# A change to a kernel

A Trainium2 kernel in raw Bass. Each change is traced through the code before it is run; then its result is given, and at the end why.

## The inputs

From the reference program:

~~~python
kernel_name = 'mk_macaron_d1_jaxref_r8_27e66d'
~~~

The reference program's inputs, by name, type and shape:

~~~text
L0_attn_x: float32 [8, 256, 256]
L0_attn_w_q: float32 [256, 256]
L0_attn_w_k: float32 [256, 256]
L0_attn_w_v: float32 [256, 256]
L0_attn_w_o: float32 [256, 256]
L0_attn_gate: float32 [1]
L0_attn_memories: float32 [4, 256, 256]
L0_attn_memory_norms: float32 [4, 256]
L0_ffn_w_gate: float32 [256, 64]
L0_ffn_w_shared_up: float32 [256, 128]
L0_ffn_w_shared_down: float32 [64, 256]
L0_ffn_w_up: float32 [64, 256, 64]
L0_ffn_w_down: float32 [64, 32, 256]
~~~

## The kernel

This version passes the check below. Parts that the changes do not touch are left out, as marked.

~~~python
from contextlib import ExitStack, contextmanager
import concourse.bass as bass
from concourse import mybir
F32 = mybir.dt.float32
BF16 = mybir.dt.bfloat16
U32 = mybir.dt.uint32
ALU = mybir.AluOpType
ACT = mybir.ActivationFunctionType
AX = mybir.AxisListType
P = 128
B, T, C = 8, 256, 256
N = B * T
NT = N // P
CC = C // P
E, H, HS = 64, 32, 64
# ... lines 16 to 25 stand in the diff
MEM = 4
CLIP = 1e-6
UNITS = 12
Q_SLOTS = (0, 0, 1, 1, 0, 2)
K_SLOTS = (0, 1, 0, 1, 2, 0)
STACK = HD * len(Q_SLOTS)
def need(eng, sem, count):
    if not (isinstance(count, int) and count <= 0):
        eng.wait_ge(sem, count)
class Own:
    def __init__(self, eng, sem):
        self.eng, self.sem, self.base, self.n = eng, sem, 0, 0
    def mark(self, ins):
        ins.then_inc(self.sem, 1)
        self.n += 1
    def settle(self):
        self.eng.wait_ge(self.sem, self.base + self.n)
    def link(self, ins):
        self.mark(ins)
        self.settle()
    @contextmanager
    def loop(self, start, end, per):
        total = self.base + self.n
        with self.eng.Fori(start, end) as i:
            self.base, self.n = i * per + (total - start * per), 0
# ... lines 51 to 57 stand in the diff
            return ctx.enter_context(nc.sbuf_tensor(name, shape, dt))
        def sem(name):
            return ctx.enter_context(nc.semaphore(name))
# ... lines 61 to 68 stand in the diff
        wsd = sb("wsd", [HS, C])
        wup = sb("wup", [P, CC, E, 2 * H])
        wdn = sb("wdn", [P, NG, C])
        X = sb("X", [P, NT, C])
        st = sb("st", [P, NT, 6])
        mean = sb("mean", [P, NT])
# ... lines 75 to 81 stand in the diff
        sh1 = sb("sh1", [P, HS])
        sh = sb("sh", [P, 2, HS])
        shT = sb("shT", [HS, 2, P])
        top8 = sb("top8", [P, 8])
# ... lines 86 to 98 stand in the diff
        hbig = [sb(f"hbig{u}", [P, EG * P]) for u in range(2)]
# ... lines 100 to 106 stand in the diff
        gt = sb("gt", [P, 4])
        mean_w = sb("mean_w", [P, P])
        causal = sb("causal", [P, 4, P], BF16)
        xn = sb("xn", [P, 2, C])
        xT2 = sb("xT2", [P, CC, T])
        qT = sb("qT", [P, CC * T])
        kT = sb("kT", [P, CC * T])
        rest = [sb(f"rest{w}", [P, CC * T]) for w in range(2)]
        part = [sb(f"part{w}", [P, 3, CC * T], BF16) for w in range(2)]
# ... lines 116 to 122 stand in the diff
        sigma = [sb(f"sigma{u}", [P, CC, T]) for u in range(2)]
        raw = sb("raw", [P, 2, MEM])
        rawc = sb("rawc", [P, 2, MEM])
        rel = sb("rel", [P, MEM])
# ... lines 127 to 129 left out
        memo = sb("memo", [P, 2, C])
        negmax = [sb(f"negmax{u}", [P, 4]) for u in range(2)]
        Pr = [sb(f"Pr{u}", [P, 512]) for u in range(2)]
        PT = [sb(f"PT{u}", [P, 512]) for u in range(2)]
        rl = sb("rl", [P, 2, NHEAD])
        mix = sb("mix", [P, 2, C])
        mixT = sb("mixT", [P, CC, T])
        x_loaded, w_loaded = sem("x_loaded"), sem("w_loaded")
        const_set, const_ready = sem("const_set"), sem("const_ready")
        dve_own = sem("dve_own")
# ... lines 140 to 153 stand in the diff
            sem("up_psum"), sem("eg_ready"), sem("h_ready"), sem("hT_psum"), sem("hT_ready"))
        y_psum, ya_ready, yb_ready = sem("y_psum"), sem("ya_ready"), sem("yb_ready")
        acc_set = [sem("acc_set0"), sem("acc_set1")]
        acc_done = [sem("acc_done0"), sem("acc_done1")]
        fin_loaded = [sem(f"fin_loaded{c}") for c in range(4)]
        summed, stored = sem("summed"), sem("stored")
        aw_loaded, gate_exp, gate_ready = sem("aw_loaded"), sem("gate_exp"), sem("gate_ready")
        xn2_ready, xT2_psum, xT2_ready = sem("xn2_ready"), sem("xT2_psum"), sem("xT2_ready")
        q_psum, q_ready, k_psum, k_ready, v_psum, v_ready = (
            sem("q_psum"), sem("q_ready"), sem("k_psum"), sem("k_ready"), sem("v_psum"), sem("v_ready"))
        expq_ready, sigma_ready = sem("expq_ready"), sem("sigma_ready")
        pool_own = sem("pool_own")
        thirds_ready, thirds_stored = sem("thirds_ready"), sem("thirds_stored")
        stacked = [sem("stacked0"), sem("stacked1")]
        raw_psum, raw_ready, rel_psum, rel_ready, wm_ready = (
            sem("raw_psum"), sem("raw_ready"), sem("rel_psum"), sem("rel_ready"), sem("wm_ready"))
        mem_psum, mem_used = sem("mem_psum"), sem("mem_used")
        s_psum, max_ready, p_ready, pt_psum, pt_ready, pv_done = (
            sem("s_psum"), sem("max_ready"), sem("p_ready"), sem("pt_psum"), sem("pt_ready"), sem("pv_done"))
        mix_ready, mixT_psum, mixT_ready, wo_psum, wo_used = (
            sem("mix_ready"), sem("mixT_psum"), sem("mixT_ready"), sem("wo_psum"), sem("wo_used"))
# ... lines 175 to 201 stand in the diff
                    for c in range(3):
# ... lines 203 to 229 stand in the diff
                    tiles = slice(4 * c, 4 * c + 4)
                    sp.dma_start(X[:, tiles, :], acc_t[0][:, tiles, :]).then_inc(fin_loaded[c], 16)
                    sp.dma_start(fin[:, tiles, :], acc_t[1][:, tiles, :]).then_inc(fin_loaded[c], 16)
            def stack(b, u):
                for w, (name, slots) in enumerate(((QS, Q_SLOTS), (KS, K_SLOTS))):
                    sp.wait_ge(thirds_ready, 2 * b + w + 1)
                    if u_first(b):
                        pass
                    else:
                        sp.wait_ge(stacked[u], (b - u) * (8 * 2 * len(Q_SLOTS)))
                    for k in range(3):
                        sp.dma_start(thirds[u, w, k].rearrange("(c p) t -> p c t", p=P),
                                     part[w][:, k, :].rearrange("p (c t) -> p c t", c=CC)).then_inc(thirds_stored, 16)
                    sp.wait_ge(thirds_stored, (2 * b + w + 1) * 48)
                    if not u_first(b):
                        sp.wait_ge(s_psum, (b - 1) * UNITS)
                    for s_, k in enumerate(slots):
                        sp.dma_start(name[u][HD * s_:HD * s_ + HD, :, :],
                                     thirds[u, w, k].rearrange("(h d) t -> d h t", d=HD)).then_inc(stacked[u], 16)
            def u_first(b):
                return isinstance(b, int) and b < 2
# ... lines 251 to 256 stand in the diff
                    attention_()
            for c in range(4):
                sp.wait_ge(summed, NT * (layers - 1) + 4 * c + 4)
                tiles = slice(4 * c, 4 * c + 4)
                sp.dma_start(out_t[:, tiles, :], X[:, tiles, :]).then_inc(stored, 16)
            sp.wait_ge(stored, 64)
# ... lines 263 to 269 stand in the diff
                g.memset(V[u][:], 1.0).then_inc(const_ready, 1)
# ... lines 271 to 281 stand in the diff
            pool.wait_ge(pool_own, 1)
            g.affine_select(out=causal[:], in_=causal[:], compare_op=ALU.is_ge, fill=-1e9, base=0,
                            pattern=[[0, 4], [-1, P]], channel_multiplier=1).then_inc(const_ready, 1)
# ... lines 285 to 319 stand in the diff
                    pool.wait_ge(thirds_stored, b * 96 - 48 + 48 * w)
                base = 1 + 8 * b + 4 * w
                g.tensor_copy(part[w][:, 0, :], src[:]).then_inc(pool_own, 1)
                pool.wait_ge(pool_own, base + 1)
                g.tensor_tensor(rest[w][:], src[:], part[w][:, 0, :], ALU.subtract).then_inc(pool_own, 1)
                pool.wait_ge(pool_own, base + 2)
                g.tensor_copy(part[w][:, 1, :], rest[w][:]).then_inc(pool_own, 1)
                pool.wait_ge(pool_own, base + 3)
                g.tensor_tensor(rest[w][:], rest[w][:], part[w][:, 1, :], ALU.subtract).then_inc(pool_own, 1)
                pool.wait_ge(pool_own, base + 4)
                g.tensor_copy(part[w][:, 2, :], rest[w][:]).then_inc(thirds_ready, 1)
            def attention_():
                pool.wait_ge(var_ready, 2)
                g.tensor_tensor(rstd[:], ve[:], minus_half[:], ALU.pow).then_inc(rstd_ready, 1)
# ... lines 334 to 336 left out
            for f in range(layers):
                moe(f)
                if attention and f == 0:
                    attention_()
        @block.scalar
        def _(act):
            a = nc.scalar
# ... lines 344 to 349 stand in the diff
                    s = 2 * i + u + NT * f
                    act.wait_ge(proj_ready, s + 1)
                    a.activation(en[:, u, :], bank[2 + u][:, HS:2 * HS + E], ACT.Exp, scale=-1.0).then_inc(e_ready, 1)
                def copy_shT(i, u):
                    s = 2 * i + u + NT * f
                    act.wait_ge(shT_psum, s + 1)
                    a.activation(shT[:, u, :], bank[5][0:HS, 0:P], ACT.Copy).then_inc(shT_ready, 1)
                def step(i, u, last=False):
# ... lines 358 to 363 left out
                with act.Fori(0, HALF - 1) as i:
                    step(i, 0)
                    step(i, 1)
# ... lines 367 to 372 stand in the diff
                    act.wait_ge(hT_psum, 2 * i + u + NG * f + 1)
                    a.activation(hT[u][:], bank[4][:], ACT.Copy).then_inc(hT_ready, 1)
                def exp_up(i, u):
                    act.wait_ge(up_psum, 2 * i + u + NG * f + 1)
                    v = bank[2 + u][:, 0:EG * 2 * H].rearrange("p (e h) -> p e h", e=EG)
                    a.activation(eg[u][:], v[:, :, 0:H], ACT.Exp, scale=-1.0).then_inc(eg_ready, 1)
                def copy_y(i, u):
                    act.wait_ge(y_psum, 2 * i + u + NG * f + 1)
                    if not (isinstance(i, int) and i == 0):
                        act.wait_ge(acc_done[0], i * 64 + (32 * u - 48 + ADDS * f))
                        act.wait_ge(acc_done[1], i * 64 + (32 * u - 48 + ADDS * f))
                    a.activation(ysb[u][:, 0:2, :], bank[5][:].rearrange("p (e c) -> p e c", e=2), ACT.Copy)\
                     .then_inc(ya_ready, 1)
# ... lines 386 to 411 left out
            def copy_qT(b, u):
# ... lines 413 to 415 left out
                a.activation(qT[:], bank[6][:], ACT.Copy).then_inc(q_ready, 1)
                act.wait_ge(q_ready, b + 1)
                a.activation(sigma[u][:].rearrange("p c t -> p (c t)"), qT[:], ACT.Exp).then_inc(expq_ready, 1)
            def copy_kT(b):
                act.wait_ge(k_psum, b + 1)
                need(act, thirds_ready, 2 * b)
                a.activation(kT[:], bank[6][:], ACT.Copy, scale=HD ** -0.5).then_inc(k_ready, 1)
            def copy_xT2(b):
                act.wait_ge(xT2_psum, b + 1)
                a.activation(xT2[:].rearrange("p c t -> p (c t)"), bank[7][:], ACT.Copy).then_inc(xT2_ready, 1)
# ... lines 426 to 429 left out
            def body(b, u, first=False, last=False):
                for n in range(UNITS):
# ... lines 432 to 439 left out
                    if n == 3 and not first:
                        act.wait_ge(mixT_psum, b)
                        a.activation(mixT[:].rearrange("p c t -> p (c t)"), bank[7][:], ACT.Copy).then_inc(mixT_ready, 1)
# ... lines 443 to 447 left out
            def attention_():
# ... lines 449 to 460 left out
                a.activation(mixT[:].rearrange("p c t -> p (c t)"), bank[7][:], ACT.Copy).then_inc(mixT_ready, 1)
            for f in range(layers):
                moe(f)
                if attention and f == 0:
                    attention_()
        @block.vector
        def _(dve):
            v = nc.vector
            own = Own(dve, dve_own)
            def stats(t):
                own.mark(v.bn_stats(st[:, t, :], X[:, t, :]))
            def variance():
                own.settle()
                own.mark(v.tensor_tensor(mean[:], st[:, :, 1], st[:, :, 4], ALU.add))
                own.mark(v.tensor_tensor(dev[:], st[:, :, 1], st[:, :, 4], ALU.subtract))
                own.link(v.tensor_tensor(ve[:], st[:, :, 2], st[:, :, 5], ALU.add))
                own.mark(v.tensor_scalar(mean[:], mean[:], 0.5, None, ALU.mult))
                own.mark(v.tensor_scalar(ve[:], ve[:], 1.0 / C, LN_EPS, ALU.mult, ALU.add))
                own.link(v.scalar_tensor_tensor(dev[:], dev[:], 0.25, dev[:], ALU.mult, ALU.mult))
# ... lines 480 to 499 stand in the diff
                    dve.wait_ge(e_ready, s + 1)
                    own.link(v.tensor_scalar_add(sg[:, u, 0:HS + E], en[:, u, :], 1.0))
                    own.link(v.reciprocal(sg[:, u, 0:HS + E], sg[:, u, 0:HS + E]))
                    own.mark(v.tensor_tensor(sh1[:], proj[:, HS:2 * HS], sg[:, u, 0:HS], ALU.mult))
                    own.link(v.max(top8[:], sg[:, u, HS:HS + E]))
                    v.tensor_tensor(sh[:, u, :], proj[:, 0:HS], sh1[:], ALU.mult).then_inc(sh_ready, 1)
                    own.mark(v.reduce_sum(ssum[:, 0:1], top8[:, 0:TOPK], AX.X))
                    own.link(v.memset(top8[:, TOPK:8], -1.0))
                    own.mark(v.reciprocal(ssum[:, 1:2], ssum[:, 0:1]))
                    own.link(v.match_replace(rep[:], top8[:], sg[:, u, HS:], -1.0))
# ... lines 510 to 570 stand in the diff
                def copy_y(i, u):
                    dve.wait_ge(y_psum, 2 * i + u + NG * f + 1)
                    if not (isinstance(i, int) and i == 0):
                        dve.wait_ge(acc_done[0], i * 64 + (32 * u - 32 + ADDS * f))
                        dve.wait_ge(acc_done[1], i * 64 + (32 * u - 32 + ADDS * f))
                    v.tensor_copy(ysb[u][:, 2:4, :], bank[6][:].rearrange("p (e c) -> p e c", e=2)).then_inc(yb_ready, 1)
# ... lines 577 to 585 left out
                with own.loop(1, NG // 2 - 1, 14) as i:
                    estep(i, 0)
                    estep(i, 1)
                estep(NG // 2 - 1, 0)
                estep(NG // 2 - 1, 1, last=True)
                for c in range(4):
                    dve.wait_ge(fin_loaded[c], 32 * (f + 1))
                    with own.loop(4 * c, 4 * c + 4, 1 if f + 1 < layers else 0) as t:
                        v.tensor_tensor(X[:, t, :], X[:, t, :], fin[:, t, :], ALU.add).then_inc(summed, 1)
                        if f + 1 < layers:
                            dve.wait_ge(summed, NT * f + t + 1)
# ... lines 597 to 614 left out
            def sigmas(b, u):
# ... lines 616 to 618 left out
                v.scalar_tensor_tensor(flat, qT[:], 0.0, flat, ALU.max, ALU.add).then_inc(sigma_ready, 1)
# ... lines 620 to 622 left out
            def rels(b):
                dve.wait_ge(rel_psum, b + 1)
                own.link(v.tensor_copy(rel[:], bank[6][:, 16:16 + MEM]))
                v.tensor_reduce(wsc[:, 0:1], rel[:], AX.X, ALU.max, negate=True).then_inc(rel_ready, 1)
# ... lines 627 to 651 left out
            def finalise(b):
# ... lines 653 to 664 left out
                v.tensor_tensor(mix[:], mix[:], memo[:], ALU.add).then_inc(mix_ready, 1)
            def residual(b):
                dve.wait_ge(wo_psum, b + 1)
                x2 = X[:, bass.ds(2 * b, 2), :]
                v.tensor_tensor(x2, x2, bank[7][:].rearrange("p (t c) -> p t c", t=2), ALU.add).then_inc(wo_used, 1)
# ... lines 670 to 694 left out
            def attention_():
                dve.wait_ge(gate_exp, 1)
                own.link(v.tensor_scalar_add(gt[:, 1:2], gt[:, 1:2], 1.0))
                own.link(v.reciprocal(gt[:, 2:3], gt[:, 1:2]))
                own.link(v.tensor_scalar(gt[:, 3:4], gt[:, 2:3], -1.0, 1.0, ALU.mult, ALU.add))
# ... lines 700 to 703 left out
                with own.loop(0, B // 2 - 1, 2 * 19) as i:
# ... lines 705 to 711 left out
            for f in range(layers):
                moe(f)
                if attention and f == 0:
                    attention_()
# ... lines 716 to 729 stand in the diff
                        last = m.matmul(bank[2 + u][:, 0:2 * HS + E], xT[:, u, P * c:P * c + P], wtok[:, c, :],
# ... lines 731 to 748 stand in the diff
                shared_down(0, 0)
                with pe.Fori(0, HALF - 1) as i:
                    project(i + 1, 0)
                    turn(i, 1)
                    shared_down(i, 1)
                    project(i + 1, 1)
                    turn(i + 1, 0)
# ... lines 756 to 766 stand in the diff
                        last.then_inc(sem_, 1)
                def up(i, u):
                    gi = 2 * i + u
                    pe.wait_ge(xd0_ready, gi + NG * f + 1)
                    pe.wait_ge(xd1_ready, gi + NG * f + 1)
                    for e in range(EG):
                        for c in range(CC):
                            last = m.matmul(bank[2 + u][:, 2 * H * e:2 * H * e + 2 * H], xdT[u][:, c, P * e:P * e + P],
                                            wup[:, c, EG * gi + e, :], start=(c == 0), stop=(c == CC - 1))
                    last.then_inc(up_psum, 1)
                def turn_hidden(i, u):
                    pe.wait_ge(h_ready, 2 * i + u + NG * f + 1)
                    for e in range(EG):
                        last = m.transpose(bank[4][:, P * e:P * e + P], hbig[u][:, P * e:P * e + P], ident[:])
                    last.then_inc(hT_psum, 1)
                def down(i, u):
                    gi = 2 * i + u
                    pe.wait_ge(hT_ready, gi + NG * f + 1)
                    if f or not isinstance(i, int) or i > 0 or u > 0:
                        pe.wait_ge(ya_ready, gi + NG * f)
                        pe.wait_ge(yb_ready, gi + NG * f)
                    for e in range(EG):
                        last = m.matmul(bank[5 + e // 2][:, C * (e % 2):C * (e % 2) + C], hT[u][:, P * e:P * e + P],
                                        wdn[:, gi, :], start=True, stop=True)
                    last.then_inc(y_psum, 1)
                def estep(i, u, last=False):
                    if not last:
                        turn_rows(i + u, 1 - u)
                    turn_hidden(i, u)
# ... lines 796 to 801 stand in the diff
                with pe.Fori(0, NG // 2 - 1) as i:
                    estep(i, 1)
                    estep(i + 1, 0)
                estep(NG // 2 - 1, 1, last=True)
            def scores(b, u, n):
# ... lines 807 to 813 left out
                for i, h in enumerate(heads):
                    m.matmul(out_[:, w * i:w * i + w], QS[u][:, h, q0:q0 + P], KS[u][:, h, 0:w],
                             start=(i == 0), stop=False, skip_group_check=True)
                diag = out_[:].rearrange("p (h t) -> p h t", t=w)[:, :, w - P:w]
                m.matmul(diag, identb[:], causal[:, 0:len(heads), :], start=False, stop=True,
# ... lines 819 to 906 left out
            def body(b, u, first=False, last=False):
                for n in range(UNITS):
# ... lines 909 to 924 left out
                    if n >= 2:
                        values(b, u, n - 2)
                    elif not first:
# ... lines 928 to 934 stand in the diff
                v_job(0)
                body(0, 0, first=True)
                with pe.Fori(0, B // 2 - 1) as i:
# ... lines 938 to 945 left out
            for f in range(layers):
                moe(f)
                if attention and f == 0:
                    attention_()
def kernel(L0_attn_x, L0_attn_w_q, L0_attn_w_k, L0_attn_w_v, L0_attn_w_o, L0_attn_gate, L0_attn_memories,
# ... lines 951 to 956 left out
    arrays = {
        "x": np.asarray(L0_attn_x).reshape(N, C),
        "w_tok": chunked(np.concatenate([np.asarray(L0_ffn_w_shared_up), np.asarray(L0_ffn_w_gate)], axis=1)),
        "w_shared_down": np.asarray(L0_ffn_w_shared_down),
        "w_up": np.asarray(L0_ffn_w_up).reshape(E, CC, P, 2 * H).transpose(2, 1, 0, 3),
        "w_down": np.asarray(L0_ffn_w_down).reshape(NG, P, C).transpose(1, 0, 2),
        "w_q": chunked(np.asarray(L0_attn_w_q).T),
        "w_k": chunked(np.asarray(L0_attn_w_k).T),
        "w_v": chunked(np.asarray(L0_attn_w_v).T),
        "w_o": chunked(np.asarray(L0_attn_w_o).T),
        "memories": chunked(np.asarray(L0_attn_memories).transpose(1, 0, 2).reshape(C, MEM * C)),
        "norms": chunked(np.asarray(L0_attn_memory_norms).T),
        "gate": np.asarray(L0_attn_gate).reshape(1, 1),
    }
    arrays = {k: np.ascontiguousarray(a) for k, a in arrays.items()}
# ... lines 972 to 980 stand in the diff
~~~

## The check

Each version is built for the chip and then run in the instruction-level simulator with its race detector on. The run must end, and the outputs must be finite and agree with the reference within bounds. A version can fail by a data race, a semaphore race, a deadlock, NaN or inf, wrong values, a read of memory that it has not written, or a refusal by the build. The simulator fills memory that was never written with NaN and refuses most reads of bytes that still belong to an earlier tile.

## Change 1, to the kernel above

~~~diff
--- before.py
+++ after.py
@@ -16,10 +16,12 @@
 TOPK, CAP = 6, 128
 EG = 4
 NG = E // EG
-ROW = C + E
+META = E + 1
+ROW = C + META
+SLOTS = E * CAP
+TABLE = SLOTS + TOPK * N
+DUMP = N + P
 HALF = NT // 2
-KEY0 = 2 * N
-DUMP = N + P
 LN_EPS = 1e-5
 NHEAD = 16
 HD = C // NHEAD
@@ -51,7 +53,7 @@
             yield i
             assert self.n == per, (self.n, per)
         self.base, self.n = total + (end - start) * per, 0
-def program(nc, x_in, w_tok, w_shared_down, w_up, w_down, w_q, w_k, w_v, w_o, memories, norms, gate, thirds, out, xn_rows, acc, layers=2, attention=True):
+def program(nc, x_in, w_tok, w_shared_down, w_up, w_down, w_q, w_k, w_v, w_o, memories, norms, gate, thirds, out, table, acc, layers=2, attention=True):
     ctx = ExitStack()
     with ctx:
         def sb(name, shape, dt=F32):
@@ -61,8 +63,11 @@
         bank = [ctx.enter_context(nc.psum_tensor(f"bank{i}", [P, 512], F32)) for i in range(8)]
         ident = sb("ident", [P, P])
         identb = sb("identb", [P, P], BF16)
-        keybase = sb("keybase", [P, HALF * P])
-        dump_row = sb("dump_row", [P, 1])
+        before = sb("before", [P, P], BF16)
+        ones = sb("ones", [P, P], BF16)
+        expert_no = sb("expert_no", [P, E])
+        slot_end = sb("slot_end", [P, E])
+        over_row = sb("over_row", [P, NT * TOPK])
         zrow = sb("zrow", [P, ROW])
         minus_half = sb("minus_half", [P, NT])
         wtok = sb("wtok", [P, CC, 2 * HS + E])
@@ -75,7 +80,7 @@
         dev = sb("dev", [P, NT])
         ve = sb("ve", [P, NT])
         rstd = sb("rstd", [P, NT])
-        xnw = sb("xnw", [P, 2, ROW])
+        rows = sb("rows", [P, NT, ROW])
         xT = sb("xT", [P, 2, CC * P])
         en = sb("en", [P, 2, HS + E])
         sg = sb("sg", [P, 2, HS + E + 2])
@@ -86,13 +91,16 @@
         rep = sb("rep", [P, E + 2])
         ssum = sb("ssum", [P, 3])
         mask = sb("mask", [P, 2, E], BF16)
-        K1 = sb("K1", [P, HALF * P])
-        L1 = sb("L1", [P, CAP])
-        K2 = sb("K2", [E, 2 * CAP])
-        L2 = sb("L2", [E, CAP])
-        ikey = sb("ikey", [P, E])
+        chosen = sb("chosen", [P, E], BF16)
+        end_of = sb("end_of", [P, 2, E])
+        fits = sb("fits", [P, E])
+        key = sb("key", [P, E])
+        key8 = sb("key8", [P, 8])
+        over = sb("over", [P, TOPK])
+        slot = sb("slot", [P, NT, TOPK], U32)
         IDX = sb("IDX", [P, E], U32)
         xg = [sb(f"xg{u}", [P, EG, ROW]) for u in range(2)]
+        meta = [sb(f"meta{u}", [P, EG, META]) for u in range(2)]
         xdT_both = sb("xdT", [P, 2, CC, EG * P])
         xdT = [xdT_both[:, u] for u in range(2)]
         eg = [sb(f"eg{u}", [P, EG, H]) for u in range(2)]
@@ -100,7 +108,7 @@
         hT = [sb(f"hT{u}", [P, EG * P]) for u in range(2)]
         ysb_both = sb("ysb", [P, 2, EG, C])
         ysb = [ysb_both[:, u] for u in range(2)]
-        fin = sb("fin", [P, NT, C])
+        fin = rows[:].rearrange("p t c -> p (t c)")[:, 0:NT * C].rearrange("p (t c) -> p t c", c=C)
         wq, wk, wv, wo = (sb(n, [P, CC, C]) for n in ("wq", "wk", "wv", "wo"))
         mems = sb("mems", [P, CC, MEM * C])
         nrm = sb("nrm", [P, CC, MEM])
@@ -116,7 +124,7 @@
         def stacks(ap, count):
             flat = ap.bitcast(BF16).rearrange("p (u h t) -> p u h t", u=count, h=NHEAD)
             return [flat[0:STACK, u] for u in range(count)]
-        QS = stacks(fin[:].rearrange("p t c -> p (t c)"), 2)
+        QS = stacks(rows[:].rearrange("p t c -> p (t c)")[:, 0:NT * C], 2)
         KS = stacks(ysb_both[:].rearrange("p u e c -> p (u e c)"), 1) + \
             stacks(xdT_both[:].rearrange("p u c s -> p (u c s)"), 1)
         V = [sb(f"V{u}", [P, 2, NHEAD, HD + 1]) for u in range(2)]
@@ -140,14 +148,13 @@
         var_ready, rstd_ready = sem("var_ready"), sem("rstd_ready")
         xn_ready, xT_psum, xT_ready, proj_ready, e_ready = (
             sem("xn_ready"), sem("xT_psum"), sem("xT_ready"), sem("proj_ready"), sem("e_ready"))
-        sh_ready, mask_ready, wrow_ready = sem("sh_ready"), sem("mask_ready"), sem("wrow_ready")
-        maskT_psum, keys_done, shT_psum, shT_ready = (
-            sem("maskT_psum"), sem("keys_done"), sem("shT_psum"), sem("shT_ready"))
+        sh_ready, mask_ready, weights_ready = sem("sh_ready"), sem("mask_ready"), sem("weights_ready")
+        empty_set, table_set, ids_set = sem("empty_set"), sem("table_set"), sem("ids_set")
+        chosen_ready, slot_psum, slot_ready, shT_psum, shT_ready = (
+            sem("chosen_ready"), sem("slot_psum"), sem("slot_ready"), sem("shT_psum"), sem("shT_ready"))
         shd_psum, x_shared = sem("shd_psum"), sem("x_shared")
-        row_stored = [sem("row_stored0"), sem("row_stored1")]
-        lists_ready, listsT_psum, idx_ready = (
-            sem("lists_ready"), sem("listsT_psum"), sem("idx_ready"))
-        gathered = [sem("gathered0"), sem("gathered1")]
+        row_ready, dispatched, meta_ready, idx_ready = sem("row_ready"), sem("dispatched"), sem("meta_ready"), sem("idx_ready")
+        slots_loaded = [sem("slots_loaded0"), sem("slots_loaded1")]
         t0_psum, t1_psum, xd0_ready, xd1_ready = (
             sem("t0_psum"), sem("t1_psum"), sem("xd0_ready"), sem("xd1_ready"))
         up_psum, eg_ready, h_ready, hT_psum, hT_ready = (
@@ -175,27 +182,25 @@
         ZPARTS = NT // 4 + 1
         INIT = [16 * NT, 16 * ZPARTS]
         ADDS = 16 * E // 2
-        def tile_of(i, u):
-            return i + HALF * u
         block = ctx.enter_context(nc.Block())
         @block.sync
         def _(sp):
             x_t = x_in.rearrange("(t p) c -> p t c", p=P)
             out_t = out.rearrange("(t p) c -> p t c", p=P)
-            rows_t = xn_rows[0:N, :].rearrange("(t p) c -> p t c", p=P)
+            slots_t = table[0:SLOTS, :].rearrange("(e p) c -> p e c", p=P)
+            empty = zrow[:].rearrange("p (o c) -> p o c", o=1)
             acc_t = [a[0:N, :].rearrange("(t p) c -> p t c", p=P) for a in acc]
             sp.dma_start(X[:], x_t).then_inc(x_loaded, 16)
             sp.dma_start(wtok[:], w_tok).then_inc(w_loaded, 16)
             sp.dma_start(wsd[:], w_shared_down).then_inc(w_loaded, 16)
+            sp.wait_ge(empty_set, 2)
+            for c in range(8):
+                sp.dma_start(slots_t[:, 8 * c:8 * c + 8, :], empty.to_broadcast([P, 8, ROW])).then_inc(table_set, 16)
             sp.dma_start(wup[:], w_up).then_inc(w_loaded, 16)
             sp.dma_start(wdn[:], w_down).then_inc(w_loaded, 16)
             for w, src in ((wq, w_q), (wk, w_k), (wv, w_v), (wo, w_o), (mems, memories), (nrm, norms)):
                 sp.dma_start(w[:], src).then_inc(aw_loaded, 16)
             sp.dma_start(gt[:, 0:1], gate.to_broadcast([P, 1])).then_inc(aw_loaded, 16)
-            sp.wait_ge(const_set, 1)
-            for u in range(2):
-                sp.dma_start(xn_rows[N + 64 * u:N + 64 * u + 64, :], zrow[64 * u:64 * u + 64, :])\
-                  .then_inc(row_stored[u], 16)
             def moe(f):
                 if f:
                     sp.wait_ge(fin_loaded[3], 32)
@@ -203,27 +208,23 @@
                         sp.wait_ge(fin_loaded[c], 32)
                 zeros = zrow[:, 0:C].rearrange("p (o c) -> p o c", o=1)
                 for c in range(ZPARTS):
-                    rows = acc[1][4 * P * c:min(4 * P * (c + 1), DUMP), :].rearrange("(t p) c -> p t c", p=P)
-                    sp.dma_start(rows, zeros.to_broadcast(list(rows.shape))).then_inc(acc_set[1], 16)
+                    part_ = acc[1][4 * P * c:min(4 * P * (c + 1), DUMP), :].rearrange("(t p) c -> p t c", p=P)
+                    sp.dma_start(part_, zeros.to_broadcast(list(part_.shape))).then_inc(acc_set[1], 16)
                 if not f:
                     sp.dma_start(acc[0][N:DUMP, :], zrow[:, 0:C]).then_inc(w_loaded, 16)
-                def store_rows(i, u):
-                    s = 2 * i + u + NT * f
-                    sp.wait_ge(wrow_ready, s + 1)
-                    sp.dma_start(rows_t[:, tile_of(i, u), :], xnw[:, u, :]).then_inc(row_stored[u], 16)
-                def store_x(i, u):
-                    s = 2 * i + u + NT * f
-                    sp.wait_ge(x_shared, s + 1)
-                    sp.dma_start(acc_t[0][:, tile_of(i, u), :], X[:, tile_of(i, u), :]).then_inc(acc_set[0], 16)
-                store_rows(0, 0)
-                with sp.Fori(0, HALF - 1) as i:
-                    store_rows(i, 1)
-                    store_x(i, 0)
-                    store_rows(i + 1, 0)
-                    store_x(i, 1)
-                store_rows(HALF - 1, 1)
-                store_x(HALF - 1, 0)
-                store_x(HALF - 1, 1)
+                with sp.Fori(0, NT) as t:
+                    sp.wait_ge(x_shared, t + NT * f + 1)
+                    sp.dma_start(acc_t[0][:, bass.ds(t, 1), :], X[:, bass.ds(t, 1), :]).then_inc(acc_set[0], 16)
+                def load_group(i, u):
+                    sp.dma_start(xg[u][:], slots_t[:, bass.ds(EG * (2 * i + u), EG), :]).then_inc(slots_loaded[u], 16)
+                sp.wait_ge(dispatched, 16 * TOPK * NT * (f + 1))
+                load_group(0, 0)
+                load_group(0, 1)
+                with sp.Fori(1, NG // 2) as i:
+                    for u in range(2):
+                        sp.wait_ge(t1_psum, 2 * i + (u - 1 + NG * f))
+                        sp.wait_ge(meta_ready, 2 * i + (u - 1 + NG * f))
+                        load_group(i, u)
                 for r in range(2):
                     sp.wait_ge(acc_done[r], ADDS * (f + 1))
                 for c in range(4):
@@ -251,6 +252,10 @@
             def attention_():
                 for b in range(B):
                     stack(b, b % 2)
+                    if b == 1:
+                        for c in range(8):
+                            sp.dma_start(slots_t[:, 8 * c:8 * c + 8, C:],
+                                         empty[:, :, C:].to_broadcast([P, 8, META])).then_inc(table_set, 16)
             for f in range(layers):
                 moe(f)
                 if attention and f == 0:
@@ -263,7 +268,9 @@
         @block.gpsimd
         def _(pool):
             g = nc.gpsimd
-            g.memset(zrow[:], 0.0).then_inc(const_set, 1)
+            g.memset(zrow[:, 0:ROW - 1], 0.0).then_inc(empty_set, 1)
+            g.iota(zrow[:, ROW - 1:ROW], [[0, 1]], base=N, channel_multiplier=1,
+                   allow_small_or_imprecise_dtypes=True).then_inc(empty_set, 1)
             g.memset(causal[:], 0.0).then_inc(pool_own, 1)
             g.memset(mean_w[:], 1.0 / T).then_inc(const_ready, 1)
             for u in range(2):
@@ -271,11 +278,16 @@
             for m in (ident, identb, hbig[0], hbig[1]):
                 g.memset(m[:], 0.0).then_inc(const_set, 1)
             g.memset(minus_half[:], -0.5).then_inc(const_set, 1)
-            g.iota(keybase[:], [[-1, HALF * P]], base=KEY0, channel_multiplier=0,
+            g.memset(before[:], 1.0).then_inc(const_set, 1)
+            g.memset(ones[:], 1.0).then_inc(const_set, 1)
+            for m, step, base in ((expert_no, 1, 0), (slot_end, CAP, CAP)):
+                g.iota(m[:], [[step, E]], base=base, channel_multiplier=0,
+                       allow_small_or_imprecise_dtypes=True).then_inc(const_set, 1)
+            g.iota(over_row[:], [[P, NT * TOPK]], base=SLOTS + 1, channel_multiplier=1,
                    allow_small_or_imprecise_dtypes=True).then_inc(const_set, 1)
-            g.iota(dump_row[:], [[0, 1]], base=N, channel_multiplier=1,
-                   allow_small_or_imprecise_dtypes=True).then_inc(const_set, 1)
-            pool.wait_ge(const_set, 8)
+            pool.wait_ge(const_set, 10)
+            g.affine_select(out=before[:], in_=before[:], compare_op=ALU.is_gt, fill=0.0, base=0,
+                            pattern=[[1, P]], channel_multiplier=-1).then_inc(const_ready, 1)
             for m in (ident, identb):
                 g.affine_select(out=m[:], in_=m[:], compare_op=ALU.not_equal, fill=1.0, base=0,
                                 pattern=[[-1, P]], channel_multiplier=1).then_inc(const_ready, 1)
@@ -285,35 +297,34 @@
             def moe(f):
                 pool.wait_ge(var_ready, 2 * f + 1)
                 g.tensor_tensor(rstd[:], ve[:], minus_half[:], ALU.pow).then_inc(rstd_ready, 1)
-                pool.wait_ge(idx_ready, f + 1)
-                for u in range(2):
-                    pool.wait_ge(row_stored[u], 16 * (1 + HALF * (f + 1)))
+                g.iota(rows[:, :, ROW - 1], [[P, NT]], base=0, channel_multiplier=1,
+                       allow_small_or_imprecise_dtypes=True).then_inc(ids_set, 1)
+                pool.wait_ge(ids_set, f + 1)
+                pool.wait_ge(table_set, 128 * (f + 1))
+                for t in range(NT):
+                    pool.wait_ge(row_ready, t + 1 + NT * f)
+                    pool.wait_ge(weights_ready, t + 1 + NT * f)
+                    pool.wait_ge(slot_ready, t + 1 + NT * f)
+                    for k in range(TOPK):
+                        g.indirect_dma_start(out=table[:, :],
+                                             out_offset=bass.IndirectOffsetOnAxis(slot[:, t, k:k + 1], 0),
+                                             in_=rows[:, t, :], in_offset=None).then_inc(dispatched, 16)
                 for r in range(2):
                     pool.wait_ge(acc_set[r], INIT[r] * (f + 1))
-                def gather(gi, e):
-                    g.indirect_dma_start(out=xg[gi % 2][:, e, :], out_offset=None, in_=xn_rows[:, :],
-                                         in_offset=bass.IndirectOffsetOnAxis(IDX[:, EG * gi + e:EG * gi + e + 1], 0))\
-                     .then_inc(gathered[gi % 2], 16)
-                def scatter(gi, e):
-                    r = e % 2
-                    if e == 0:
-                        pool.wait_ge(ya_ready, gi + NG * f + 1)
-                    if e == 2:
-                        pool.wait_ge(yb_ready, gi + NG * f + 1)
-                    if 2 * gi + e // 2 > 0:
-                        pool.wait_ge(acc_done[r], (2 * gi + e // 2) * 16 + ADDS * f)
-                    g.indirect_dma_start(out=acc[r][:, :],
-                                         out_offset=bass.IndirectOffsetOnAxis(IDX[:, EG * gi + e:EG * gi + e + 1], 0),
-                                         in_=ysb[gi % 2][:, e, :], in_offset=None, compute_op=ALU.add)\
-                     .then_inc(acc_done[r], 16)
-                for gi in range(NG + 2):
-                    if 2 <= gi < NG:
-                        pool.wait_ge(h_ready, gi - 1 + NG * f)
+                for gi in range(NG):
                     for e in range(EG):
-                        if gi < NG:
-                            gather(gi, e)
-                        if gi >= 2:
-                            scatter(gi - 2, e)
+                        r = e % 2
+                        if e == 0:
+                            pool.wait_ge(idx_ready, gi + NG * f + 1)
+                            pool.wait_ge(ya_ready, gi + NG * f + 1)
+                        if e == 2:
+                            pool.wait_ge(yb_ready, gi + NG * f + 1)
+                        if 2 * gi + e // 2 > 0:
+                            pool.wait_ge(acc_done[r], (2 * gi + e // 2) * 16 + ADDS * f)
+                        g.indirect_dma_start(out=acc[r][:, :],
+                                             out_offset=bass.IndirectOffsetOnAxis(IDX[:, EG * gi + e:EG * gi + e + 1], 0),
+                                             in_=ysb[gi % 2][:, e, :], in_offset=None, compute_op=ALU.add)\
+                         .then_inc(acc_done[r], 16)
             def thirds_of(src, ready, w, b):
                 pool.wait_ge(ready, b + 1)
                 if not (isinstance(b, int) and b == 0):
@@ -344,6 +355,9 @@
             def moe(f):
                 def copy_xT(i, u):
                     s = 2 * i + u + NT * f
+                    act.wait_ge(xn_ready, s + 1)
+                    a.activation(rows[:, bass.ds(2 * i + u, 1), 0:C].rearrange("p o c -> p (o c)"), xn[:, u, :], ACT.Copy)\
+                     .then_inc(row_ready, 1)
                     act.wait_ge(xT_psum, s + 1)
                     a.activation(xT[:, u, :], bank[u][:, 0:CC * P], ACT.Copy).then_inc(xT_ready, 1)
                 def exp_gates(i, u):
@@ -367,6 +381,10 @@
                 step(HALF - 1, 0)
                 step(HALF - 1, 1, last=True)
                 def copy_xd(i, u):
+                    act.wait_ge(slots_loaded[u], i * 16 + 16 * (NG // 2 * f + 1))
+                    if not (isinstance(i, int) and 2 * i + u < 2 and not f):
+                        act.wait_ge(h_ready, 2 * i + u + NG * f - 1)
+                    a.activation(meta[u][:], xg[u][:, :, C:ROW], ACT.Copy).then_inc(meta_ready, 1)
                     act.wait_ge(t0_psum, 2 * i + u + NG * f + 1)
                     a.activation(xdT[u][:, 0, :], bank[0][:], ACT.Copy).then_inc(xd0_ready, 1)
                 def copy_hT(i, u):
@@ -480,20 +498,21 @@
                 v.tensor_tensor(ve[:], ve[:], dev[:], ALU.add).then_inc(var_ready, 1)
             own.mark(v.memset(sg[:, 0, HS + E:], -1.0))
             own.mark(v.memset(sg[:, 1, HS + E:], -1.0))
-            dve.wait_ge(const_set, 8)
-            own.mark(v.tensor_scalar_add(keybase[E:P, :], keybase[E:P, :], -float(HALF * P)))
+            dve.wait_ge(const_set, 10)
             dve.wait_ge(x_loaded, 16)
             with own.loop(0, NT, 1) as t:
                 stats(t)
             variance()
             def moe(f):
                 dve.wait_ge(rstd_ready, 2 * f + 1 if attention else f + 1)
+                v.tensor_copy(chosen[:], expert_no[:]).then_inc(chosen_ready, 1)
                 def normalise(i, u):
-                    s = 2 * i + u + NT * f
-                    t = tile_of(i, u)
-                    dve.wait_ge(row_stored[u], 16 * (1 + HALF * f) + i * 16)
-                    v.tensor_scalar(xnw[:, u, 0:C], X[:, t, :], mean[:, bass.ds(t, 1)], rstd[:, bass.ds(t, 1)],
-                                    ALU.subtract, ALU.mult).then_inc(xn_ready, 1)
+                    t = 2 * i + u
+                    if f or not (isinstance(i, int) and i == 0):
+                        dve.wait_ge(xT_psum, t + NT * f - 1)
+                        dve.wait_ge(row_ready, t + NT * f - 1)
+                    v.tensor_scalar(xn[:, u, :], X[:, bass.ds(t, 1), :].rearrange("p o c -> p (o c)"), mean[:, bass.ds(t, 1)],
+                                    rstd[:, bass.ds(t, 1)], ALU.subtract, ALU.mult).then_inc(xn_ready, 1)
                 def route(i, u):
                     s = 2 * i + u + NT * f
                     proj = bank[2 + u]
@@ -510,61 +529,62 @@
                     v.tensor_tensor(mask[:, u, :], rep[:, 0:E], sg[:, u, HS:HS + E], ALU.is_lt).then_inc(mask_ready, 1)
                     own.link(v.tensor_scalar(ssum[:, 2:3], ssum[:, 1:2], 0.5, None, ALU.mult))
                     dve.wait_ge(mask_ready, s + 1)
-                    v.scalar_tensor_tensor(xnw[:, u, C:ROW], sg[:, u, HS:HS + E], ssum[:, 2:3], mask[:, u, :],
-                                           ALU.mult, ALU.mult).then_inc(wrow_ready, 1)
-                def collect(i, u):
-                    s = 2 * i + u + NT * f
-                    t = tile_of(i, u)
-                    q = slice(64 * u, 64 * u + 64)
-                    dve.wait_ge(maskT_psum, s + 1)
-                    v.tensor_tensor(K1[q, bass.ds(P * i, P)], bank[4][q, 0:P], keybase[q, bass.ds(P * i, P)], ALU.mult)\
-                     .then_inc(keys_done, 1)
-                    dve.wait_ge(shd_psum, s + 1)
-                    v.scalar_tensor_tensor(X[:, t, :], bank[6 + u][:, 0:C], 0.5, X[:, t, :], ALU.mult, ALU.add)\
+                    own.mark(v.tensor_tensor(end_of[:, u, :], slot_end[:], mask[:, u, :], ALU.mult))
+                    v.scalar_tensor_tensor(rows[:, bass.ds(2 * i + u, 1), C:C + E].rearrange("p o c -> p (o c)"),
+                                           sg[:, u, HS:HS + E], ssum[:, 2:3], mask[:, u, :],
+                                           ALU.mult, ALU.mult).then_inc(weights_ready, 1)
+                def place(i, u):
+                    t = 2 * i + u
+                    s = t + NT * f
+                    at = bank[4 + 3 * u][:, 0:E]
+                    dve.wait_ge(slot_psum, s + 1)
+                    own.link(v.tensor_tensor(fits[:], at, end_of[:, u, :], ALU.is_lt))
+                    own.link(v.scalar_tensor_tensor(key[:], at, 1.0, fits[:], ALU.add, ALU.mult))
+                    v.tensor_tensor(chosen[:], chosen[:], mask[:, u, :], ALU.add).then_inc(chosen_ready, 1)
+                    own.link(v.max(key8[:], key[:]))
+                    own.link(v.scalar_tensor_tensor(over[:], key8[:, 0:TOPK], 0.0, over_row[:, bass.ds(TOPK * t, TOPK)],
+                                                    ALU.is_equal, ALU.mult))
+                    v.scalar_tensor_tensor(slot[:, bass.ds(t, 1), :].rearrange("p o k -> p (o k)"), key8[:, 0:TOPK], -1.0,
+                                           over[:], ALU.add, ALU.add).then_inc(slot_ready, 1)
+                def add_shared(i, u):
+                    t = 2 * i + u
+                    x = X[:, bass.ds(t, 1), :].rearrange("p o c -> p (o c)")
+                    dve.wait_ge(shd_psum, t + NT * f + 1)
+                    v.scalar_tensor_tensor(x, bank[6][:, C * u:C * u + C], 0.5, x, ALU.mult, ALU.add)\
                      .then_inc(x_shared, 1)
                 normalise(0, 0)
                 normalise(0, 1)
                 route(0, 0)
-                with own.loop(0, HALF - 1, 18) as i:
+                with own.loop(0, HALF - 1, 28) as i:
                     normalise(i + 1, 0)
                     route(i, 1)
-                    collect(i, 0)
+                    place(i, 0)
+                    add_shared(i, 0)
                     normalise(i + 1, 1)
                     route(i + 1, 0)
-                    collect(i, 1)
+                    place(i, 1)
+                    add_shared(i, 1)
                 route(HALF - 1, 1)
-                collect(HALF - 1, 0)
-                collect(HALF - 1, 1)
-                dve.wait_ge(keys_done, NT * (f + 1))
-                def top_keys(lists, keys):
-                    for r in range(CAP // 8):
-                        own.link(v.max(lists[:, 8 * r:8 * r + 8], keys[:]))
-                        own.link(v.match_replace(keys[:], lists[:, 8 * r:8 * r + 8], keys[:], 0.0))
-                top_keys(L1, K1)
-                own.mark(v.tensor_copy(K2[:, 0:CAP], L1[0:E, :]))
-                own.link(v.tensor_copy(K2[:, CAP:], L1[E:P, :]))
-                top_keys(L2, K2)
-                v.tensor_copy(ssum[0:1, 0:1], L2[0:1, 0:1]).then_inc(lists_ready, 1)
-                dve.wait_ge(listsT_psum, f + 1)
-                own.link(v.tensor_scalar(ikey[:], bank[7][:, 256:256 + E], -1.0, float(KEY0), ALU.mult, ALU.add))
-                v.tensor_scalar(IDX[:], ikey[:], dump_row[:, 0:1], None, ALU.min).then_inc(idx_ready, 1)
+                place(HALF - 1, 0)
+                add_shared(HALF - 1, 0)
+                place(HALF - 1, 1)
+                add_shared(HALF - 1, 1)
                 def copy_xd(i, u):
                     dve.wait_ge(t1_psum, 2 * i + u + NG * f + 1)
                     v.tensor_copy(xdT[u][:, 1, :], bank[1][:]).then_inc(xd1_ready, 1)
                 def hidden(i, u):
                     gi = 2 * i + u
+                    dve.wait_ge(meta_ready, gi + NG * f + 1)
+                    v.tensor_copy(IDX[:, bass.ds(EG * gi, EG)], meta[u][:, :, META - 1]).then_inc(idx_ready, 1)
                     up = bank[2 + u][:, 0:EG * 2 * H].rearrange("p (e h) -> p e h", e=EG)
                     dve.wait_ge(eg_ready, gi + NG * f + 1)
                     own.link(v.tensor_scalar_add(eg[u][:], eg[u][:], 1.0))
                     own.link(v.reciprocal(eg[u][:], eg[u][:]))
                     own.link(v.tensor_tensor(eg[u][:], up[:, :, 0:H], eg[u][:], ALU.mult))
                     own.link(v.tensor_tensor(eg[u][:], up[:, :, H:], eg[u][:], ALU.mult))
-                    w = xg[u][:].rearrange("p e c -> p (e c)")[:, bass.ds(EG * gi + C, EG, ROW + 1)]
-                    w = w.rearrange("p (e o) -> p e o", o=1).to_broadcast([P, EG, H])
-                    diag = hbig[u][:].rearrange("p (e q) -> p e q", e=EG)
                     for e in range(EG):
                         last = v.tensor_scalar(hbig[u][:, e * P + e * H:e * P + e * H + H], eg[u][:, e, :],
-                                               xg[u][:, e, bass.ds(EG * gi + C + e, 1)], None, ALU.mult)
+                                               meta[u][:, e, bass.ds(EG * gi + e, 1)], None, ALU.mult)
                         if e < EG - 1:
                             own.mark(last)
                     last.then_inc(h_ready, 1)
@@ -716,14 +736,14 @@
         @block.tensor
         def _(pe):
             m = nc.tensor
-            pe.wait_ge(const_ready, 2)
-            pe.wait_ge(w_loaded, 80)
+            pe.wait_ge(const_ready, 7)
+            pe.wait_ge(w_loaded, 32)
             def moe(f):
                 def project(i, u):
                     s = 2 * i + u + NT * f
                     pe.wait_ge(xn_ready, s + 1)
                     for c in range(CC):
-                        last = m.transpose(bank[u][:, P * c:P * c + P], xnw[:, u, P * c:P * c + P], ident[:])
+                        last = m.transpose(bank[u][:, P * c:P * c + P], xn[:, u, P * c:P * c + P], ident[:])
                     last.then_inc(xT_psum, 1)
                     pe.wait_ge(xT_ready, s + 1)
                     for c in range(CC):
@@ -731,18 +751,19 @@
                                         start=(c == 0), stop=(c == CC - 1))
                     last.then_inc(proj_ready, 1)
                 def turn(i, u):
-                    s = 2 * i + u + NT * f
-                    q = slice(64 * u, 64 * u + 64)
+                    t = 2 * i + u
+                    s = t + NT * f
                     pe.wait_ge(sh_ready, s + 1)
                     pe.wait_ge(mask_ready, s + 1)
-                    if f or not isinstance(i, int) or i > 0 or u > 0:
-                        pe.wait_ge(keys_done, s)
-                    m.matmul(bank[4][q, 0:P], mask[:, u, :], identb[:], start=True, stop=True).then_inc(maskT_psum, 1)
                     m.transpose(bank[5][0:HS, 0:P], sh[:, u, :], ident[:]).then_inc(shT_psum, 1)
+                    pe.wait_ge(chosen_ready, t + ((NT + 1) * f + 1))
+                    m.matmul(bank[4 + 3 * u][:, 0:E], ones[:], chosen[:], start=True, stop=False)
+                    m.matmul(bank[4 + 3 * u][:, 0:E], before[:], mask[:, u, :], start=False, stop=True)\
+                     .then_inc(slot_psum, 1)
                 def shared_down(i, u):
                     s = 2 * i + u + NT * f
                     pe.wait_ge(shT_ready, s + 1)
-                    m.matmul(bank[6 + u][:, 0:C], shT[:, u, :], wsd[:], start=True, stop=True).then_inc(shd_psum, 1)
+                    m.matmul(bank[6][:, C * u:C * u + C], shT[:, u, :], wsd[:], start=True, stop=True).then_inc(shd_psum, 1)
                 project(0, 0)
                 project(0, 1)
                 turn(0, 0)
@@ -756,11 +777,9 @@
                     shared_down(i + 1, 0)
                 turn(HALF - 1, 1)
                 shared_down(HALF - 1, 1)
-                pe.wait_ge(lists_ready, f + 1)
-                m.transpose(bank[7][:, 256:256 + E], L2[:], ident[0:E, 0:E]).then_inc(listsT_psum, 1)
                 def turn_rows(i, u):
                     gi = 2 * i + u
-                    pe.wait_ge(gathered[u], 64 * (NG // 2 * f + 1) + i * 64)
+                    pe.wait_ge(slots_loaded[u], i * 16 + 16 * (NG // 2 * f + 1))
                     for c, sem_ in enumerate((t0_psum, t1_psum)):
                         for e in range(EG):
                             last = m.transpose(bank[c][:, P * e:P * e + P], xg[u][:, e, P * c:P * c + P], ident[:])
@@ -796,6 +815,7 @@
                     if not last:
                         up(i + u, 1 - u)
                     down(i, u)
+                pe.wait_ge(w_loaded, 80)
                 turn_rows(0, 0)
                 up(0, 0)
                 estep(0, 0)
@@ -928,7 +948,6 @@
                         values(b - 1, 1 - u, n + UNITS - 2)
             def attention_():
                 pe.wait_ge(aw_loaded, 112)
-                pe.wait_ge(const_ready, 6)
                 turn_x(0)
                 q_job(0)
                 k_job(0)
@@ -972,9 +991,9 @@
     nc = bacc.Bacc("TRN2", target_bir_lowering=False, num_devices=1)
     args = [nc.dram_tensor(k, a.shape, F32, kind="ExternalInput").ap() for k, a in arrays.items()]
     out = nc.dram_tensor("out", (N, C), F32, kind="ExternalOutput").ap()
-    xn_rows = nc.dram_tensor("xn_rows", (DUMP, ROW), F32, kind="Internal").ap()
+    table = nc.dram_tensor("table", (TABLE, ROW), F32, kind="Internal").ap()
     acc = [nc.dram_tensor(f"acc{r}", (DUMP, C), F32, kind="Internal").ap() for r in range(2)]
     thirds = nc.dram_tensor("thirds", (2, 2, 3, C, T), BF16, kind="Internal").ap()
-    program(nc, *args, thirds, out, xn_rows, acc)
+    program(nc, *args, thirds, out, table, acc)
     r = run_bass_kernel_spmd(nc, [arrays], core_ids=[0])
     return r.results[0]["out"].reshape(B, T, C)
~~~

### Trace

1. Hunks in order.
 - Constants: META=65, ROW=321, SLOTS=8192, TABLE=20480; KEY0 goes.
 - `xn_rows` becomes `table`. Key buffers go; `before`, `ones`, `expert_no`, `slot_end`, `over_row`, `rows`, `chosen`, `slot` and `meta` arrive. `fin` and `QS` alias `rows`.
 - Semaphores: `empty_set`, `table_set`, `ids_set`, `chosen_ready`, `slot_psum`, `slot_ready`, `row_ready`, `dispatched`, `meta_ready`, `slots_loaded`.
 - SP: eight table fills between the loads of `wsd` and `wup`; group loads; a metadata reset at b == 1.
 - Pool: new constants, six scatters per tile, then the output scatters.
 - Act: copies into `rows` and `meta`.
 - DVE: `place`, `add_shared`, `IDX` per group.
 - PE: `const_ready` 7, `w_loaded` 32 at the start and 80 later; slot matmuls in banks 4 and 7; the shared output in halves of bank 6.

2. Space. `rows` takes 16·321·4 = 20544 bytes. Removed are `fin` 16384, `keybase` 4096, `K1` 4096, `xnw` 2560 and the lists at about 2300. The other additions are about 6 KiB, so the total does not grow.

3. Slot arithmetic. `chosen` starts at e on every partition, so `ones` gives 128e, plus 128e-free counts from earlier tiles. `before` keeps j − p > 0, which counts earlier tokens of the same tile. Hence `at` = 128e + rank. `end_of` is 128(e+1) where the mask is 1 and 0 elsewhere, so `fits` means chosen and rank < 128. bf16 holds e + count ≤ 79 exactly. Key 0 selects `over_row`: the largest slot is 8193 + 95·128 + 127 − 1 = 20479, the last row of the table. In bounds.

4. Constant counts. `const_set`: four memsets, `minus_half`, `before`, `ones`, two iotas and `over_row` make 10. `const_ready`: `mean_w`, two V, `before`, two identities and `causal` make 7. `empty_set` reaches 2. These waits all ask for the complete totals.

5. Table order. The fills give `table_set` 8·16 = 128, and Pool waits for 128 before scattering. The reset makes 256 for f=1. Does the reset meet layer 0's loads? SP first waits `acc_done` at ADDS, which depends on every group having been loaded and used. Stale x columns in empty slots are finite and their weight is zero. SP waits `dispatched` 16·6·16 = 1536 before loading, again the whole total. A load for i=1, u=0 waits `t1_psum` ≥ 1 and `meta_ready` ≥ 1, the two readers of `xg[0]`. Closed.

6. The `w_loaded` waits. SP issues
`sp.dma_start(wtok[:], w_tok).then_inc(w_loaded, 16)` and `sp.dma_start(wsd[:], w_shared_down).then_inc(w_loaded, 16)`, then `sp.wait_ge(empty_set, 2)`, eight fills, then `wup` and `wdn`, each also adding 16 to `w_loaded`. The zero fill of `acc[0][N:DUMP]` adds a fifth 16. The total is 80, and the former wait asked for 80. PE now does `pe.wait_ge(w_loaded, 32)` and goes on to read `wtok` in `project` and `wsd` in `shared_down`.
 Does anything between `wsd` and `wup` hold SP until the first two land? `empty_set` comes from two Pool instructions on `zrow`; the fills raise `table_set`, which SP does not await. Nothing closes it. So four, even five, DMAs can be in flight on one semaphore.
 "DMA: Bandwidth & Descriptors" in the Trainium skill says that each engine posts its own +1, that completion is not FIFO per issuing engine, and that two in-flight DMAs sharing a semaphore can satisfy a partial count early. For example wtok 12 + wsd 12 + wup 8 = 32 opens the wait with part of `wtok` missing.

7. Could another wait repair it? PE's `xn_ready` descends from DVE's `x_loaded`, Pool's `rstd` and `const_set`; none follows `wtok` or `wsd`. The later `pe.wait_ge(w_loaded, 80)` stands after the routing phase. The wait at 32 can be met by different increments, and that remains.

8. Bank 6. `shared_down(i, 1)` writes `bank[6][:, C * u:C * u + C]` at columns 256–511, while `add_shared(i, 0)` reads columns 0–255. PE's `turn(i, 1)` waits `chosen_ready` ≥ t+1, raised by the third operation of `place(i, 0)`. DVE then runs `max`, `over` and `slot` before it reads bank 6. `shT_ready` for (i,1) needs only `sh_ready` from `route(i, 1)`, earlier on DVE. Act's copy for project(i+1,1) cannot come before it, since PE issues that project after `shared_down(i, 1)`. So write and read may overlap in one bank and the same quadrants. The PSUM page of the Trainium skill states that TensorE writing and VectorE reading one bank × quadrant collide even at disjoint columns. This is a second fault, possible on some schedules.

9. Slot banks 4 and 7. `place` finishes both PSUM reads under `own.link` before `chosen_ready`, and the next matmul waits on it. `ones` with start=True and `before` with start=False form one closed group. No fault there.

10. `rows`. Act writes C columns, DVE E columns, Pool the id column; the scatter waits `row_ready` and `weights_ready`, and the ids were awaited with `ids_set`. `xn` for tile t waits `xT_psum` and `row_ready` ≥ t−1, its two readers from t−2. `meta[u]` is rewritten only after `h_ready` of gi−2, and its `IDX` copy precedes that on DVE. `hidden` waits `meta_ready` first. Some Act and attention lines are left out and are not judged.

11. Weighing. The `w_loaded` wait of 32 stands at the head of PE's stream, has no ordering against the later increments on the same semaphore, and is met before any use of bank 6. The bank 6 overlap comes second, during routing. The forecast is a semaphore race at `pe.wait_ge(w_loaded, 32)`.

Verdict before the run: it fails with a semaphore race (chance of passing: 12 in 100).

### Result

The version failed with a semaphore race.

~~~text
SemaphoreRace: PE (I-4638) waits for semaphore $101 w_loaded >= 32, which can be met by SP (I-53) (incremented it to 16), SP (I-54) (incremented it to 32) and also by SP (I-64) (incremented it to 48), SP (I-65) (incremented it to 64): on hardware the wait may pass after either.
~~~

## Trying a fix

Step 6 found it: PE (I-4638) waits for $101 w_loaded >= 32, meant for SP's I-53 and I-54, while I-64 and I-65 may supply increments early. The expert weights and the acc[0] fill need their own semaphore, leaving w_loaded a complete total of 32.

~~~diff
--- before.py
+++ after.py
@@ -143,5 +143,5 @@
         mix = sb("mix", [P, 2, C])
         mixT = sb("mixT", [P, CC, T])
-        x_loaded, w_loaded = sem("x_loaded"), sem("w_loaded")
+        x_loaded, w_loaded, ew_loaded = sem("x_loaded"), sem("w_loaded"), sem("ew_loaded")
         const_set, const_ready = sem("const_set"), sem("const_ready")
         dve_own = sem("dve_own")
@@ -197,6 +197,6 @@
             for c in range(8):
                 sp.dma_start(slots_t[:, 8 * c:8 * c + 8, :], empty.to_broadcast([P, 8, ROW])).then_inc(table_set, 16)
-            sp.dma_start(wup[:], w_up).then_inc(w_loaded, 16)
-            sp.dma_start(wdn[:], w_down).then_inc(w_loaded, 16)
+            sp.dma_start(wup[:], w_up).then_inc(ew_loaded, 16)
+            sp.dma_start(wdn[:], w_down).then_inc(ew_loaded, 16)
             for w, src in ((wq, w_q), (wk, w_k), (wv, w_v), (wo, w_o), (mems, memories), (nrm, norms)):
                 sp.dma_start(w[:], src).then_inc(aw_loaded, 16)
@@ -212,5 +212,5 @@
                     sp.dma_start(part_, zeros.to_broadcast(list(part_.shape))).then_inc(acc_set[1], 16)
                 if not f:
-                    sp.dma_start(acc[0][N:DUMP, :], zrow[:, 0:C]).then_inc(w_loaded, 16)
+                    sp.dma_start(acc[0][N:DUMP, :], zrow[:, 0:C]).then_inc(ew_loaded, 16)
                 with sp.Fori(0, NT) as t:
                     sp.wait_ge(x_shared, t + NT * f + 1)
@@ -816,5 +816,5 @@
                         up(i + u, 1 - u)
                     down(i, u)
-                pe.wait_ge(w_loaded, 80)
+                pe.wait_ge(ew_loaded, 48)
                 turn_rows(0, 0)
                 up(0, 0)
~~~

Both waits now ask for complete totals: 32 for wtok and wsd, 48 for wup, wdn and the acc[0] fill, which still precedes the scatters through PE and ya_ready. One semaphore is added. Any wait on w_loaded in a left-out line would be a risk. The bank 6 overlap of step 8 is untouched and may now show, as may a fault in the table scatters; a pass is still likelier than not. Chance of passing: 77 in 100.

The patched version failed with a data race.

~~~text
PsumBankConflict: PSUM bank conflict (core 0): DVE READ(bank6) and the earlier PE WRITE(bank6) both use PSUM bank 6, partitions 0-31, and nothing orders them: the earlier instruction is PE instruction #20 and engine DVE is only synchronized with PE instructions through #12. Two engines may not access one 2048-byte PSUM bank within the same 32-partition quadrant at the same time, reads included and whether or not their bytes overlap (here partitions 0-127 on PE and 0-127 on DVE): the bank is one single-ported RAM per partition and the hardware does not arbitrate. On trn2 the NEFF runs to completion and NRT reports TRAINIUM_NC_ERROR_TYPE_PSUM_COLLISION (NRT_EXEC_COMPLETED_WITH_ERR, code 1004), a colliding read can return corrupted data and a colliding Activation or DVE write is mostly dropped; measured for every pairing of a PE write, an Activation read or write and a DVE read or write in one block, clean across quadrants and across banks. Order the two with a semaphore wait, or put them on different banks. (neuron-cc's scheduler fences such pairs, in a pass concourse does not run; Til
~~~

### A second try, on top of the first

The w_loaded message is gone; the fault of step 8, hidden by it, now shows. The message, cut at its end, puts a DVE read of bank 6 beside PE instruction #20. Counted from `project(0, 0)`, #12 is `shared_down(0, 0)` and #20 is `shared_down(0, 1)`, assuming every PE instruction is counted. `add_shared(0, 0)` has waited only for #12, while PE passes `turn(0, 1)` once `place(0, 0)` raises `chosen_ready`, before that read. The change to halves of bank 6 set it off. Each read must finish before PE may write the other half. With `add_shared` ahead of `place`, the existing `chosen_ready` wait supplies this; no semaphore or free bank is needed. The slip recurs for u = 1 and after the loop, so all four pairs are exchanged.

~~~diff
--- before.py
+++ after.py
@@ -559,15 +559,15 @@
                     normalise(i + 1, 0)
                     route(i, 1)
+                    add_shared(i, 0)
                     place(i, 0)
-                    add_shared(i, 0)
                     normalise(i + 1, 1)
                     route(i + 1, 0)
+                    add_shared(i, 1)
                     place(i, 1)
-                    add_shared(i, 1)
                 route(HALF - 1, 1)
+                add_shared(HALF - 1, 0)
                 place(HALF - 1, 0)
-                add_shared(HALF - 1, 0)
+                add_shared(HALF - 1, 1)
                 place(HALF - 1, 1)
-                add_shared(HALF - 1, 1)
                 def copy_xd(i, u):
                     dve.wait_ge(t1_psum, 2 * i + u + NG * f + 1)
~~~

Every bank 6 read now precedes the chosen_ready increment that the next turn needs, so the next shared_down follows it. No circle arises: PE issues shared_down(i, u) before it needs place(i, u), and its shT copy needs only sh_ready. The 28 own counts per iteration stay. A left-out Act order could still deadlock, or the table scatters could show a hidden fault, but neither looks likely. Chance of passing: 84 in 100.

The patched version passed the check.

The run confirms both cures together, simulated but not run on a chip. The first cure alone failed at bank 6, and the second was not run without the first. The fourth exchange was not needed: no `shared_down` follows `add_shared(HALF - 1, 1)` in its layer. "needs only sh_ready" is false: `copy_shT` waits for `shT_psum`, and `turn` also waits for `mask_ready`. The slot matmuls of the next `turn` can no longer overlap `add_shared`; its transpose into bank 5 does not wait for `chosen_ready` and still can. A PE wait on `x_shared` before `shared_down` is another place for the order; it was not run.

## Why change 1 failed

The first rule comes from the DMA page of the Trainium skill. Each engine posts its own +1, completion is not FIFO per issuing engine, and two in-flight DMAs sharing a semaphore can fill a count early. PE could then read `wtok` or `wsd` before they have fully landed, so a chip would be harmed too. The passing kernel used the same semaphore for five transfers, but `pe.wait_ge(w_loaded, 80)` asked for all five: 5·16 = 80.

The second rule comes from the skill's PSUM page. A TensorE write and a VectorE read may not use one bank and quadrant at the same time, even at disjoint columns, and the hardware does not arbitrate. Before the change `bank[6 + u]` put neighbouring tiles in different banks. The wait for `keys_done` in `turn`, raised before the bank was read, was therefore enough for the other tile's `shared_down`.

The trace in hindsight. The forecast was right, by the right cause. Step 6 decided it, and step 7 found no other wait that orders the loads.

Step 2 is false in "about 6 KiB": the additions beside `rows` sum to 5116 bytes. The total still shrinks, with 29444 bytes removed against 25660 added, so nothing turned on it.

Step 8 was right about the overlap as well. Its "needs only `sh_ready`" is false in the same way as in the second try, but `route(i, 1)` also raises `mask_ready` before `place(i, 0)`, so nothing turned on it. The first run stopped at the semaphore, and the bank 6 overlap showed once that was mended. The patched version keeps the halves of bank 6 and orders them through `chosen_ready`.

Step 10 set aside left-out Act and attention lines. The patched version passed with them in place, but that does not explain them line by line.

To carry over. When a wait on a DMA semaphore asks for less than the semaphore's total, list every DMA that increments it. Check that each increment the wait does not count is ordered after the wait, or after the increments that the wait counts. When it moves two tiles into one PSUM bank, check that two engines' accesses to the same 32-partition quadrant of the bank are ordered, whatever the columns.
